# Three-hop graph convolution followed by multi-head edge attention with segment softmax

A Trainium2 kernel in raw Bass, and a series of changes to it. Each change is traced through the code, then its result is given.

The kernel ranks the edges by source and destination with one-hot matmuls, scatters them as records to DRAM, and then runs three hops of weighted neighbour sums, each followed by a dense layer. A layer norm, a projection and an attention stage over 416 chunks of 128 edges come after the hops. In the attention scoring loop the PE transposes keys, encodes edge features and looks up node rows; ACT applies ReLU and copies small columns; the vector engine builds one-hots, multiplies and reduces per head. Every engine has its own instruction stream, and explicit semaphores with cumulative counts order the reuse of PSUM banks and of small rotating SBUF slots such as `encr`, `prod` and `onehotb`.

## The inputs

The reference program's inputs, by name, type and shape:

~~~text
x: float32 [3125, 256]
src: int32 [50000]
dst: int32 [50000]
edge_attr_3: float32 [50000, 3]
edge_weight: float32 [50000]
L0_gnn_Wn: float32 [3, 256, 256]
L0_gnn_bn: float32 [3, 256]
L0_gnn_Ws: float32 [3, 256, 256]
L0_gnn_bs: float32 [3, 256]
L1_gnn_W: float32 [256, 256]
L1_gnn_a_src: float32 [8, 32]
L1_gnn_a_dst: float32 [8, 32]
L1_gnn_edge_W: float32 [256, 3]
L1_gnn_edge_b: float32 [256]
L1_gnn_bias: float32 [256]
~~~

## The kernel

This version passes the check below. Parts that the changes do not touch are left out, as marked.

~~~python
from contextlib import ExitStack
import numpy as np
import concourse.bass as bass
from concourse import mybir
F32 = mybir.dt.float32
BF16 = mybir.dt.bfloat16
I32 = mybir.dt.int32
ALU = mybir.AluOpType
ACT = mybir.ActivationFunctionType
X = mybir.AxisListType.X
P = 128
SHIFT = 7
N = 3125
D = 256
E = 50000
HOPS = 3
HEADS = 8
HD = D // HEADS
EF = 3
NW = 26
HI = 32
USED = (N + P - 1) // P
EP = 125
EC = E // EP
U = 8
NC = 416
assert EP * EC == E and EC % U == 0 and NC % 16 == 0 and NC % U == 0 and NW % 2 == 0
assert NC >= (E + USED * (P - 1)) // P and NW * P >= N
REC = 8
HX = D + HEADS
NB = NC // 16
LAG = 2
BIG = 1.0e38
EPS = 1e-5
def build(nc, x, src, dst, edge_attr, edge_weight, Wn, bn, Ws, bs, W, a_src, a_dst, edge_W, edge_b, bias, out,
          debug=()):
    dbg = dict(debug)
    with ExitStack() as ctx:
        def sb(name, shape, dt=F32, where=ctx):
            return where.enter_context(nc.sbuf_tensor(name, shape, dt))
        def sem(name):
            return ctx.enter_context(nc.semaphore(name))
        def dram(name, shape):
            return nc.dram_tensor(name, shape, F32, kind="Internal").ap()
# ... lines 45 to 74 left out
        TERMS = 2 * EP + P
# ... lines 76 to 86 left out
        BW = HOPS * D
# ... lines 88 to 113 left out
        stg = sb("stg", [P, 2, 2 * D])
        stgT = sb("stgT", [P, 2, 2 * D])
        elu = sb("elu", [P, 2, 2 * D])
        gath = sb("gath", [P, U, D])
        idx = sb("idx", [P, U], I32)
        onehot = sb("onehot", [P, 4, P])
        val = sb("val", [P, 4, HX])
        parts12 = acc[:, :, :].rearrange("p w d -> p (w d)").bitcast(BF16)
        h_parts = [parts12[:, i * NW * HX:(i + 1) * NW * HX].rearrange("p (w d) -> p w d", w=NW) for i in range(2)]
        h_parts.append(recs[0][:, :, :].rearrange("p c k -> p (c k)").bitcast(BF16)[:, 0:NW * HX]
                       .rearrange("p (w d) -> p w d", w=NW))
        encr = elu[:, :, :].rearrange("p a (s d) -> p (a s) d", s=2)
        prod = stg[:, :, :].rearrange("p a (s d) -> p (a s) d", s=2)
        eaT = stgT[0:36, :, :].rearrange("p s d -> p (s d)").bitcast(BF16)[:, 0:8 * P].rearrange("p (s d) -> p s d", s=2)
        onehotb = sb("onehotb", [P, 4, P], BF16)
        stat = sb("stat", [P, NW, 4])
        s_sb = sb("s_sb", [P, NC, HEADS])
        dot = sb("dot", [P, NC, HEADS])
        sde = sb("sde", [P, NC, HEADS])
        alT = recs[0][:, 0:NC, :].rearrange("p (b c) k -> p b (c k)", b=NB)
        ends = sb("ends", [P, NB, 4])
        brk = acc[:, :, :].rearrange("p w d -> p (w d)")[:, 0:NB * (P + 1)]
        x0f = x0[:, :, :].rearrange("p w d -> p (w d)")
        el = x0f[0:HEADS, 0:8 * NC].rearrange("h (k c) -> h k c", k=8)
        eh = x0f[0:HEADS, 8 * NC:12 * NC].rearrange("h (c b k) -> h c b k", c=16, k=4)
# ... lines 139 to 141 left out
        bank = [ctx.enter_context(nc.psum_tensor(f"bank{i}", [P, 512], F32)) for i in range(8)]
        s_const = sem("consts_made")
        s_lane = sem("iota_made")
        s_in = sem("edges_loaded")
        s_w = sem("weight_block_loaded")
        s_wT_pe = sem("weight_transposed")
        s_wT = sem("weight_stored")
        s_small = sem("small_weights_loaded")
        s_rec = sem("records_built")
        s_fill = sem("rows_prefilled")
        s_keys = sem("keys_split")
        s_oh = sem("onehots_built")
        s_hist = sem("histogram_done")
        s_d = sem("vector_step")
        s_hd = sem("histogram_step")
        s_cum = sem("window_starts_summed")
        s_base = sem("base_table_made")
        s_win = sem("windows_counted")
        s_seed = sem("table_seeded")
        s_hiT = sem("window_onehot_transposed")
        s_hiTs = sem("window_onehot_stored")
        s_row = sem("keys_broadcast")
        s_tab = sem("table_copied")
        s_look = sem("table_read")
        s_upd = sem("table_updated")
        s_rank = sem("ranks_taken")
# ... lines 168 to 217 left out
        def nodes(t, cols=None):
            return t.rearrange("(w p) d -> p w d", p=P)
        def windows(engine, row, c, n):
            return nc.values_load_multi_w_load_instructions(
                row[0:1, bass.ds(c, n)], engines=(engine,), min_val=0, max_val=NW - 1,
                skip_runtime_bounds_check_because="a count of the USED windows, less one")[1]
        groups = EC // U
        def split(eng, parts, full, sem_, q):
            for i in range(3):
                nc.vector.tensor_copy(parts[i], full).then_inc(sem_, 1)
                eng.wait_ge(sem_, q + 2 * i + 1)
                if i < 2:
                    nc.vector.tensor_tensor(full, full, parts[i], ALU.subtract).then_inc(sem_, 1)
                    eng.wait_ge(sem_, q + 2 * i + 2)
        def turn(k):
            return k if k < HOPS else k + 1
        FULLW = N // P
        zero_tile = ohlo[:, 0:NC * REC * 2 // P, :].bitcast(F32).rearrange("p a b -> p (a b)")
        LN_STEPS = 6
        AL_ENDS = 6
        AL_CARRY = 17
        dotT = dot[:, :, :].rearrange("p (b c) h -> p b (c h)", b=NB)
        sdeT = sde[:, :, :].rearrange("p (b c) h -> p b (c h)", b=NB)
        brk3 = brk.rearrange("p (b e) -> p b e", b=NB)
        block = ctx.enter_context(nc.Block())
        @block.sync
        def _(sp):
            sp.dma_start(src_i[0:EP, :], src.rearrange("(p c) -> p c", c=EC)).then_inc(s_in, 16)
            sp.dma_start(dst_i[0:EP, :], dst.rearrange("(p c) -> p c", c=EC)).then_inc(s_in, 16)
            sp.dma_start(w_in[0:EP, :], edge_weight.rearrange("(p c) -> p c", c=EC)).then_inc(s_in, 16)
            sp.dma_start(ea_in[0:EP, :, :], edge_attr.rearrange("(p c) k -> p c k", c=EC)).then_inc(s_in, 16)
            for m in range(2 * HOPS + 1):
                if m >= 1:
                    sp.wait_ge(s_wT_pe, m)
                mat = W if m == 2 * HOPS else (Wn, Ws)[m % 2][m // 2]
                sp.dma_start(wraw[:, :, :], mat.rearrange("(a p) k -> p a k", p=P)).then_inc(s_w, 16)
            for k in range(HOPS):
                sp.dma_start(bias2[0:1, k, :], bn[k:k + 1, :]).then_inc(s_small, 16)
                sp.dma_start(bias2[1:2, k, :], bs[k:k + 1, :]).then_inc(s_small, 16)
            with nc.allow_non_contiguous_dma(reason="three short columns"):
                sp.dma_start(ew4[0:EF, :], edge_W.rearrange("o k -> k o")).then_inc(s_small, 16)
            sp.dma_start(ew4[EF:EF + 1, :], edge_b.rearrange("(a o) -> a o", a=1)).then_inc(s_small, 16)
            for t, v in ((asrc_b, a_src.rearrange("(a h) d -> a (h d)", a=1)),
                         (adst_b, a_dst.rearrange("(a h) d -> a (h d)", a=1)),
                         (bias_b, bias.rearrange("(a o) -> a o", a=1))):
                sp.dma_start(t[:, :], v.broadcast_to([P, D])).then_inc(s_small, 16)
            sp.wait_ge(s_split, 6)
            for a in range(3):
                sp.dma_start(bias6[2 * a:2 * a + 2, :, :], b_parts[:, a, :, :]).then_inc(s_small, 16)
            sp.wait_ge(s_split, 11)
            for a in range(3):
                for b in range(3):
                    r0 = 4 * (3 * a + b)
                    sp.dma_start(ew36[r0:r0 + 4, :], ew_parts[:, b, :]).then_inc(s_small, 16)
            sp.wait_ge(s_fill, 1)
            for r in rows_dram:
                sp.dma_start(r.rearrange("(p c) k -> p (c k)", p=P), zero_tile).then_inc(s_fill, 16)
            for q in s_scat:
                sp.wait_ge(q, 16 * EC)
            sp.wait_ge(s_tab, EC + 2)
            for k in range(2):
                sp.dma_start(recs[k][:, 0:NC, :], rows_dram[k].rearrange("(p c) k -> p c k", p=P)).then_inc(s_back, 16)
            sp.wait_ge(s_x0z, 2)
            for t in (x0, hcur):
                sp.dma_start(t[:, 0:FULLW, 0:D], x[0:FULLW * P, :].rearrange("(w p) d -> p w d", p=P)).then_inc(s_x, 16)
                sp.dma_start(t[0:N - FULLW * P, FULLW, 0:D], x[FULLW * P:N, :]).then_inc(s_x, 16)
            for k in range(HOPS - 1):
                sp.wait_ge(s_new, NW * (k + 1))
                sp.dma_start(nodes(h_dram[k]), hcur[:, :, :]).then_inc(s_hst, 16)
            sp.wait_ge(s_new, NW * (HOPS + 1))
            sp.dma_start(nodes(hh_dram), x0[:, :, 0:D]).then_inc(s_hst, 16)
            sp.wait_ge(s_ln, LN_STEPS + 2)
            sp.dma_start(nodes(ss_dram), s_src[:, :, :]).then_inc(s_hst, 16)
            sp.wait_ge(s_al, AL_ENDS)
            sp.dma_start(edge_dram, ends[:, :, :].rearrange("p b k -> p (b k)")).then_inc(s_end, 16)
            sp.wait_ge(s_end, 16)
            sp.dma_start(eh[:, :, :, :].rearrange("h c b k -> h c (b k)"),
                         edge_dram.rearrange("(c h) k -> h c k", h=HEADS)).then_inc(s_end, 16)
            sp.wait_ge(s_al, AL_CARRY)
            sp.dma_start(carry_dram, eo[:, :, :, :].rearrange("h c b k -> h (c b k)")).then_inc(s_end, 16)
# ... lines 298 to 306 left out
        def _(pool):
# ... lines 308 to 316 left out
            pool.affine_select(out=triu[:, :], in_=ones[:, :], compare_op=ALU.is_gt, fill=0.0, base=0,
                               pattern=[[1, P]], channel_multiplier=-1).then_inc(s_lane, 1)
            pool.wait_ge(s_fill, 1 + 32)
            pool.wait_ge(s_rec, 6)
            for k in range(2):
                with pool.Fori(0, groups // 2) as t:
                    for h in range(2):
                        g = 2 * t + h
                        pool.wait_ge(s_leave, g + groups * k + 1)
                        pool.wait_ge(s_pos, g + groups * k + 1)
                        pool.nop(nofuse=True)
                        for j in range(U):
# ... lines 329 to 333 left out
            def gather(p, t, table, ring, first):
                for j in range(U):
                    if ring is not None and not first:
                        pool.wait_ge(s_mm, ring * NC + (t - 1) * U + j + 1)
                        pool.nop(nofuse=True)
                    if j % 4 == 0:
                        pool.wait_ge(s_idx, p * (2 * NC // U + 2) + 2 * t + j // 4 + 1)
                        pool.nop(nofuse=True)
                    o = gath[:, j, :] if ring is not None else gath[:, j, 0:HEADS]
                    pool.indirect_dma_start(
                        out=o, out_offset=None, in_=table,
                        in_offset=bass.IndirectOffsetOnAxis(ap=idx[:, j:j + 1], axis=0)).then_inc(s_g[j], 16)
            for k in range(HOPS):
                if k >= 1:
                    pool.wait_ge(s_hst, 16 * k)
                gather(k, 0, x if k == 0 else h_dram[k - 1], k, k == 0)
                with pool.Fori(1, NC // U) as t:
                    gather(k, t, x if k == 0 else h_dram[k - 1], k, False)
            pool.wait_ge(s_hst, 16 * (HOPS + 1))
            pool.nop(nofuse=True)
            with pool.Fori(0, NC // U) as t:
# ... lines 355 to 359 left out
        def _(pe):
            pe.wait_ge(s_const, 4)
            for m in range(2 * HOPS + 1):
                pe.wait_ge(s_w, 16 * (m + 1))
                if m >= 2:
                    pe.wait_ge(s_wT, m - 1)
                for a in range(2):
                    for b in range(2):
                        i = pe.transpose(bank[m % 2][:, b * D + a * P:b * D + (a + 1) * P],
                                         wraw[:, a, b * P:(b + 1) * P], identf[:, :])
                i.then_inc(s_wT_pe, 1)
            for k in range(2):
                def count(t, start, stop):
                    for j in range(U):
                        c = t * U + j
                        if j == 0:
                            pe.wait_ge(s_oh, k * (groups + 1) + t + 2)
                        i = pe.matmul(bank[0][0:HI, 0:P], ohhi[0:EP, bass.ds(c, 1), :].rearrange("p c k -> p (c k)"),
                                      ohlo[0:EP, bass.ds(c, 1), :].rearrange("p c k -> p (c k)"),
                                      start=start and j == 0, stop=stop and j == U - 1, skip_group_check=True)
                    return i
                pe.wait_ge(s_wT, 2 * HOPS + 1)
                count(0, True, False)
                with pe.Fori(1, groups - 1) as t:
                    count(t, False, False)
                count(groups - 1, False, True).then_inc(s_hist, 1)
                pe.wait_ge(s_hd, 10 * k + 4)
                pe.matmul(bank[1][0:HI, 0:1], triu[0:HI, 0:HI], small[:, 2:3], start=True, stop=True).then_inc(s_cum, 1)
                pe.wait_ge(s_hd, 10 * k + 9)
                pe.matmul(bank[1][0:1, 0:NC], ones[0:USED, 0:1], started[0:USED, :], start=True,
                          stop=True).then_inc(s_win, 1)
                if k:
                    pe.wait_ge(s_tab, EC // 2 + 1)
                pe.matmul(bank[2][0:HI, 0:P], identf[0:HI, 0:HI], table0[:, :], start=True, stop=False,
                          skip_group_check=True).then_inc(s_seed, 1)
                def spread(t, s, n, cold):
                    h, rows = bank[3 + s][0:HI, :], bank[5 + s]
                    if not cold:
                        pe.wait_ge(s_hiTs, n - 1)
                    for j in range(4):
                        pe.matmul(h[:, j * EP:(j + 1) * EP],
                                  ohhi[0:EP, bass.ds(t * U + 4 * s + j, 1), :].rearrange("p c k -> p (c k)"),
                                  identb[0:EP, 0:EP], start=True, stop=True, skip_group_check=True)
                    yield
                    if not cold:
                        pe.wait_ge(s_rank, n - 1)
                    pe.wait_ge(s_kst, n + 2 * k + 1)
                    for j in range(4):
                        i = pe.transpose(rows[0:EP, j * EP:(j + 1) * EP],
                                         kst[0:EP, 4 * s + j:4 * s + j + 1].broadcast_to([EP, EP]),
                                         identf[0:EP, 0:EP])
                    i.then_inc(s_row, 1)
                    yield
                def rank_step(t, first, last=False):
                    for s in range(2):
                        n = 2 * (groups * k + t) + s
                        pe.wait_ge(s_hiTs, n + 1)
                        if not first:
                            pe.wait_ge(s_rank, n - 1)
                        ahead = iter(()) if last and s else spread(t + s, 1 - s, n + 1, first and s == 0)
                        for half in range(2):
                            pe.wait_ge(s_tab, (EC // 2 + 1) * k + U // 2 * t + 2 * s + half + 1)
                            for j in (2 * half, 2 * half + 1):
                                pe.matmul(bank[7 * s][0:EP, j * P:(j + 1) * P], ohhiT[:, 4 * s + j, :],
                                          table[:, half, :], start=True, stop=True,
                                          skip_group_check=True).then_inc(s_look, 1)
                            for j in (2 * half, 2 * half + 1):
                                c = t * U + 4 * s + j
# ... lines 428 to 438 left out
                rank_step(groups - 1, False, True)
            pe.wait_ge(s_rank, 4 * groups)
            def sum_chunks(k, t, first):
                for j in range(U):
                    n = k * NC + t * U + j
                    pe.wait_ge(s_g[j], 16 * (turn(k) * (NC // U) + t + 1))
                    pe.wait_ge(s_oneh, n + 1)
                    if not (first and j < 4):
                        pe.wait_ge(s_add, n - 3)
                    pe.matmul(bank[j % 4][:, 0:D], onehot[:, j % 4, :], gath[:, j, :], start=True,
                              stop=True).then_inc(s_mm, 1)
            def dense(k, t, first):
                parts = 4 if k < HOPS else 2
                for s in range(2):
                    n = k * NW + 2 * t + s
                    pe.wait_ge(s_stg, n + 1)
                    if not first:
                        pe.wait_ge(s_stTs, n - 1)
                    for q in range(parts):
                        i = pe.transpose(bank[4 + s][:, q * P:(q + 1) * P], stg[:, s, q * P:(q + 1) * P], identf[:, :])
                    i.then_inc(s_stT, 1)
                for s in range(2):
                    n = k * NW + 2 * t + s
                    pe.wait_ge(s_stTs, n + 1)
                    if not first:
                        pe.wait_ge(s_new, n - 1)
                    for q in range(parts):
                        i = pe.matmul(bank[6 + s][:, 0:D], stgT[:, s, q * P:(q + 1) * P],
                                      wT[:, 2 * k + q // 2, q % 2, :], start=q == 0, stop=k == HOPS and q == parts - 1)
                    if k < HOPS:
                        i = pe.matmul(bank[6 + s][:, 0:D], onesb[:, :], bias6[:, k, :], start=False, stop=True)
                    i.then_inc(s_lin, 1)
# ... lines 471 to 481 left out
            def transpose_features(g, s):
                pe.wait_ge(s_fst, g + 1)
                pe.wait_ge(s_fsl, g + 1)
                pe.nop(nofuse=True)
                for j in range(4):
                    i = pe.transpose(bank[s][0:36, 0:2 * P].bitcast(BF16)[:, j * P:(j + 1) * P], fst[:, 4 * s + j, 0:36],
                                     identb[:, :])
                i.then_inc(s_eaT, 1)
            def score(t, first):
                ws = windows(mybir.EngineType.PE, win_next, t * U, U) if not first else (
                    (None, *windows(mybir.EngineType.PE, win_next, 1, U - 1)))
                for j in range(U):
                    n = t * U + j
                    if not (first and j < 2):
                        pe.wait_ge(s_oneh, HOPS * NC + n - 1)
                    pe.transpose(bank[2 + j % 2][:, 0:P // 2].bitcast(BF16), fst[:, j, 36:37].broadcast_to([P, P]),
                                 identb[:, :]).then_inc(s_lrow, 1)
                    if j % 4 == 0:
                        pe.wait_ge(s_eaTs, 2 * t + j // 4 + 1)
                    if not (first and j < 2):
                        pe.wait_ge(s_relu, n - 1)
                    pe.matmul(bank[4 + j % 2][:, 0:D], eaT[:, j // 4, (j % 4) * P:(j % 4 + 1) * P], ew36[:, :],
                              start=True, stop=True).then_inc(s_enc, 1)
                    if not (first and j == 0):
                        look_up(n - 1, (j - 1) % U, ws[j], first and 1 <= j < 3)
                    if j % 4 == 1:
                        transpose_features(2 * t + j // 4 + 1, 1 - j // 4)
            def look_up(n, j, w, cold):
                pe.wait_ge(s_oneh, HOPS * NC + n + 1)
                if not cold:
                    pe.wait_ge(s_em, (HOPS - 1) * NW + n - 1)
                    pe.wait_ge(s_sde, n - 1)
                for i in range(3):
                    mm = pe.matmul(bank[6 + j % 2][:, 0:HX], onehotb[:, j % 4, :],
                                   h_parts[i][:, bass.ds(w, 1), :].rearrange("p c k -> p (c k)"),
                                   start=i == 0, stop=i == 2)
                mm.then_inc(s_hd_, 1)
            pe.wait_ge(s_split, 22)
            transpose_features(0, 0)
            score(0, True)
            with pe.Fori(1, NC // U) as t:
                score(t, False)
            look_up(NC - 1, U - 1, windows(mybir.EngineType.PE, win_next, NC, 1)[0], False)
# ... lines 525 to 535 left out
            def attend(t):
                for j in range(U):
                    n = HOPS * NC + t * U + j
                    pe.wait_ge(s_val, t * U + j + 1)
                    pe.wait_ge(s_vx, t * U + j + 1)
                    pe.wait_ge(s_oneh, NC + n + 1)
                    pe.wait_ge(s_add, n - 3)
                    pe.matmul(bank[4 + j % 4][:, 0:HX], onehot[:, j % 4, :], val[:, j % 4, :], start=True,
                              stop=True).then_inc(s_mm, 1)
            with pe.Fori(0, NC // U) as t:
                attend(t)
        @block.scalar
        def _(act):
            for m in range(2 * HOPS + 1):
                act.wait_ge(s_wT_pe, m + 1)
                nc.scalar.copy(wT[:, m, :, :].rearrange("p a o -> p (a o)"), bank[m % 2][:, :]).then_inc(s_wT, 1)
            for k in range(2):
                act.wait_ge(s_seed, k + 1)
                nc.scalar.copy(table[:, 0, :], bank[2][0:HI, 0:P]).then_inc(s_tab, 1)
                def stage(c, j):
                    nc.scalar.copy(kst[0:EP, j:j + 4], key_f[0:EP, bass.ds(c, 4)]).then_inc(s_kst, 1)
                stage(0, 0)
                stage(4, 4)
                def step(t):
                    for j in range(U):
                        n = EC * k + t * U + j
                        if j % 4 == 0:
                            g = 2 * (groups * k + t) + j // 4
                            act.wait_ge(s_row, g + 1)
                            if k > 0 or not isinstance(t, int):
                                act.wait_ge(s_look, n - 4)
                            nc.scalar.copy(ohhiT[:, j:j + 4, :],
                                           bank[3 + j // 4][0:HI, 0:4 * EP].rearrange("p (a e) -> p a e", a=4)).then_inc(s_hiTs, 1)
                        if j % 4 == 2:
                            act.wait_ge(s_eq, 5 * (2 * (groups * k + t) + j // 4) + 4)
                            act.nop(nofuse=True)
                            stage((t + 1) * U + j - 2, j - 2)
                        if j % 2:
                            act.wait_ge(s_upd, EC // 2 * k + U // 2 * t + j // 2 + 1)
                            nc.scalar.copy(table[:, (j // 2 + 1) % 2, :], bank[2][0:HI, 0:P]).then_inc(s_tab, 1)
                step(0)
                with act.Fori(1, groups) as t:
                    step(t)
            def dense(k, t):
                parts = 4 if k < HOPS else 2
                for s in range(2):
                    n = k * NW + 2 * t + s
                    act.wait_ge(s_stT, n + 1)
                    nc.scalar.copy(stgT[:, s, 0:parts * P], bank[4 + s][:, 0:parts * P]).then_inc(s_stTs, 1)
                if k < HOPS - 1:
                    for s in range(2):
                        n = k * NW + 2 * t + s
                        act.wait_ge(s_em, n + 1)
                        nc.scalar.activation(elu[:, s, 0:D], bank[6 + s][:, 0:D], ACT.Relu).then_inc(s_ea, 1)
                        nc.scalar.activation(elu[:, s, D:2 * D], elu[:, s, D:2 * D], ACT.Exp).then_inc(s_ea, 1)
            def stage_idx(p, t, h, first=False):
                if not (first and p == 0):
                    for j in range(4 * h, 4 * h + 4):
                        act.wait_ge(s_g[j], 16 * (p * (NC // U) + t))
                    act.nop(nofuse=True)
                if p == HOPS and not first:
                    nc.scalar.copy(s_sb[:, bass.ds((t - 1) * U + 4 * h, 4), :],
                                   gath[:, 4 * h:4 * h + 4, 0:HEADS]).then_inc(s_ss, 1)
                r, col = (recs[0], 1) if p < HOPS else (recs[1], 0)
                nc.scalar.copy(idx[:, 4 * h:4 * h + 4],
                               r[:, bass.ds(t * U + 4 * h, 4), col].bitcast(I32)).then_inc(s_idx, 1)
            act.wait_ge(s_back, 32)
            act.wait_ge(s_lo7, 2)
# ... lines 604 to 616 left out
            def stage_recs(c, j):
                e = recs[1][:, bass.ds(c, 4), 2:8].bitcast(BF16)
                nc.scalar.copy(fst[:, j:j + 4, 36], lo_s[:, bass.ds(c, 4)]).then_inc(s_fsl, 1)
                for a in range(3):
                    i = nc.scalar.copy(fst[:, j:j + 4, 12 * a:12 * a + 12].rearrange("p c (b f) -> p c b f", b=3),
                                       e[:, :, 4 * a:4 * a + 4].unsqueeze(2).broadcast_to([P, 4, 3, 4]))
                i.then_inc(s_fst, 1)
# ... lines 624 to 627 left out
            def keep_s_dst(n, j):
                act.wait_ge(s_hd_, n + 1)
                act.nop(nofuse=True)
                nc.scalar.copy(sde[:, bass.ds(n, 1), :].rearrange("p c h -> p (c h)"),
                               bank[6 + j % 2][:, D:HX]).then_inc(s_sde, 1)
            def store_features(g, s):
                act.wait_ge(s_eaT, g + 1)
                nc.scalar.copy(eaT[:, s, :], bank[s][0:36, 0:2 * P].bitcast(BF16)).then_inc(s_eaTs, 1)
            def score(t):
                for j in range(U):
                    n = t * U + j
                    act.wait_ge(s_enc, n + 1)
                    if not (isinstance(t, int) and j < 4):
                        act.wait_ge(s_em, (HOPS - 1) * NW + n - 3)
                    nc.scalar.activation(encr[:, j % 4, :], bank[4 + j % 2][:, 0:D], ACT.Relu).then_inc(s_relu, 1)
                    if not (isinstance(t, int) and j == 0):
                        keep_s_dst(n - 1, (j - 1) % U)
                    if j % 4 == 2:
                        store_features(2 * t + j // 4 + 1, 1 - j // 4)
                    if j % 4 == 3:
                        stage_recs((t + 1) * U + j - 3, j - 3)
                        stage_idx(HOPS, t + 1, j // 4)
            store_features(0, 0)
            score(0)
            with act.Fori(1, NC // U) as t:
                score(t)
            keep_s_dst(NC - 1, U - 1)
            for i in range(2 * NB):
                act.wait_ge(s_alT, i + 1)
                nc.scalar.copy((alT if i < NB else dotT)[:, i % NB, :], bank[i % 2][:, 0:P]).then_inc(s_alTs, 1)
            for b in range(NB):
                act.wait_ge(s_mx, b + 1)
# ... lines 660 to 665 left out
            def attend(t):
                for j in range(U):
                    n = t * U + j
                    act.wait_ge(s_mm, HOPS * NC + n - 3)
                    act.nop(nofuse=True)
                    nc.scalar.copy(val[:, j % 4, D:HX], s_sb[:, bass.ds(n, 1), :].rearrange("p c h -> p (c h)")
                                   ).then_inc(s_vx, 1)
                    if j % 4 == 3:
                        stage_idx(HOPS + 1, t + 1, j // 4)
# ... lines 675 to 682 left out
        def _(dve):
            v = nc.vector
            v.memset(zero_tile, 0.0).then_inc(s_fill, 1)
            dve.wait_ge(s_lane, 7)
            v.tensor_copy(iota_f[:, :], iota_i[:, :]).then_inc(s_const, 1)
            v.tensor_copy(iota_b[:, :], iota_i[:, 0:P]).then_inc(s_const, 1)
            v.tensor_copy(lane_f[:, :], lane_i[:, :]).then_inc(s_const, 1)
            v.tensor_copy(identb[:, :], identf[:, :]).then_inc(s_const, 1)
            v.memset(key_f[0:EP, EC:EC + U], 0.0).then_inc(s_const, 1)
            v.memset(earlier[0:EP, 0:EP], 1.0).then_inc(s_const, 1)
# ... lines 693 to 707 left out
            dve.wait_ge(s_rec, 7)
            dve.wait_ge(s_fill, 33)
            for k in range(2):
                key = (src_i, dst_i)[k]
                if k:
                    dve.wait_ge(s_upd, EC // 2)
                    dve.wait_ge(s_row, 2 * groups)
                v.tensor_copy(key_f[0:EP, 0:EC], key[0:EP, :]).then_inc(s_keys, 1)
                v.tensor_scalar(lo_i[0:EP, :], key[0:EP, :], P - 1, None, ALU.bitwise_and).then_inc(s_keys, 1)
# ... lines 717 to 734 left out
                dve.wait_ge(s_hist, k + 1)
                v.tensor_copy(hist[:, :], bank[0][0:HI, 0:P]).then_inc(s_hd, 1)
                dve.wait_ge(s_hd, q + 1)
                v.tensor_reduce(small[:, 0:1], hist[:, :], X, ALU.add).then_inc(s_hd, 1)
# ... lines 739 to 820 left out
            def sum_chunks(k, t):
# ... lines 822 to 826 left out
                for j in range(U):
# ... lines 828 to 833 left out
                    if k < HOPS:
                        v.tensor_scalar(onehot[:, j % 4, :], iota_f[:, 0:P], lo_s[:, bass.ds(c, 1)],
                                        recs[0][:, bass.ds(c, 1), 2], ALU.is_equal, ALU.mult).then_inc(s_oneh, 1)
                    else:
                        v.tensor_scalar(onehot[:, j % 4, :], iota_f[:, 0:P], lo_s[:, bass.ds(c, 1)], None,
                                        ALU.is_equal).then_inc(s_oneh, 1)
                        dve.wait_ge(s_g[j], 16 * (turn(k) * (NC // U) + t + 1))
                        v.tensor_tensor(val[:, j % 4, 0:D].rearrange("p (h d) -> p h d", h=HEADS),
                                        gath[:, j, :].rearrange("p (h d) -> p h d", h=HEADS),
                                        s_sb[:, bass.ds(c, 1), :].rearrange("p c h -> p (c h)").unsqueeze(2)
                                        .broadcast_to([P, HEADS, HD]), ALU.mult).then_inc(s_val, 1)
                    if not (isinstance(t, int) and j < LAG):
                        add(k, n - LAG, (j - LAG) % U, ws[j])
            def add(k, n, j, w):
                wide = D if k < HOPS else HX
                b = bank[j % 4] if k < HOPS else bank[4 + j % 4]
                dve.wait_ge(s_mm, n + 1)
                dve.wait_ge(s_add, n) if not (isinstance(n, int) and n == 0) else None
                a = acc[:, bass.ds(w, 1), 0:wide].rearrange("p c d -> p (c d)")
                v.tensor_tensor(a, a, b[:, 0:wide], ALU.add).then_inc(s_add, 1)
            def dense(k, t, first):
                parts = 2 if k < HOPS else 1
                for s in range(2):
                    w = 2 * t + s
                    n = k * NW + w
                    if not first:
                        dve.wait_ge(s_stT, n - 1)
                    if k < HOPS:
                        v.tensor_copy(stg[:, s, 0:D], acc[:, bass.ds(w, 1), 0:D].rearrange("p c d -> p (c d)")
                                      ).then_inc(s_d, 1)
                        v.tensor_copy(stg[:, s, D:2 * D], hcur[:, bass.ds(w, 1), :].rearrange("p c d -> p (c d)")
                                      ).then_inc(s_stg, 1)
                    else:
                        v.tensor_copy(stg[:, s, 0:D], hcur[:, bass.ds(w, 1), :].rearrange("p c d -> p (c d)")
                                      ).then_inc(s_stg, 1)
                for s in range(2):
                    w = 2 * t + s
                    n = k * NW + w
                    h = hcur[:, bass.ds(w, 1), :].rearrange("p c d -> p (c d)")
                    y = bank[6 + s][:, 0:D]
                    xw = x0[:, bass.ds(w, 1), 0:D].rearrange("p c d -> p (c d)")
                    dve.wait_ge(s_lin, n + 1)
                    if k < HOPS - 1:
                        if not first:
                            dve.wait_ge(s_new, n - 1)
                        v.tensor_scalar(elu[:, s, D:2 * D], y, 0.0, None, ALU.min).then_inc(s_em, 1)
                    elif k == HOPS - 1:
                        v.tensor_tensor(h, xw, y, ALU.add).then_inc(s_new, 1)
                    else:
                        v.tensor_copy(xw, y).then_inc(s_new, 1)
                if k < HOPS - 1:
                    for s in range(2):
                        w = 2 * t + s
                        n = k * NW + w
                        dve.wait_ge(s_ea, 2 * n + 2)
                        v.scalar_tensor_tensor(out=hcur[:, bass.ds(w, 1), :].rearrange("p c d -> p (c d)"),
                                               in0=elu[:, s, D:2 * D], scalar=-1.0, in1=elu[:, s, 0:D],
                                               op0=ALU.add, op1=ALU.add).then_inc(s_new, 1)
            def layer_norm(q, r):
# ... lines 893 to 905 left out
                v.tensor_scalar(var, var, 1.0 / D, EPS, ALU.mult, ALU.add).then_inc(s_ln, 1)
                dve.wait_ge(s_sq, 1 if q == 0 else 2)
                v.reciprocal(inv, root).then_inc(s_ln, 1)
                dve.wait_ge(s_ln, q + 5)
# ... lines 910 to 913 left out
            for k in range(HOPS):
                if k:
                    dve.wait_ge(s_hst, 16 * k)
                v.memset(acc[:, :, :], 0.0).then_inc(s_clr, 1)
                dve.wait_ge(s_clr, k + 1)
                sum_chunks(k, 0)
                with dve.Fori(1, NC // U) as t:
                    sum_chunks(k, t)
                ws = windows(mybir.EngineType.DVE, win_late[0], NC, LAG)
                for n in range(LAG):
                    add(k, k * NC + NC - LAG + n, U - LAG + n, ws[n])
                dve.wait_ge(s_add, NC * (k + 1))
                dense(k, 0, k == 0)
                with dve.Fori(1, NW // 2) as t:
                    dense(k, t, False)
            dve.wait_ge(s_new, HOPS * NW)
            R = 3 * 2 * groups + HOPS * NW
            layer_norm(0, R)
            R += 2
            dense(HOPS, 0, False)
            with dve.Fori(1, NW // 2) as t:
                dense(HOPS, t, False)
            dve.wait_ge(s_new, (HOPS + 1) * NW)
            h4 = x0[:, :, 0:D]
            pr = acc[:, :, 0:D]
# ... lines 939 to 952 left out
            v.tensor_copy(full, recs[1][:, 0:NC, 3:7]).then_inc(s_split, 1)
            dve.wait_ge(s_split, 12)
            rb = recs[1][:, 0:NC, 2:8].bitcast(BF16)
            split(dve, [rb[:, :, 4 * i:4 * i + 4] for i in range(3)], full, s_split, 12)
            v.tensor_copy(lo_s[:, NC:NC + U], lo_s[:, NC - U:NC]).then_inc(s_lo7, 1)
            dve.wait_ge(s_lo7, 3)
            dve.wait_ge(s_hst, 16 * (HOPS + 1))
            split(dve, [h_parts[i][:, :, :] for i in range(3)], x0[:, :, :], s_split, 17)
            def score(t):
                for j in range(U):
                    n = t * U + j
                    cold = isinstance(t, int)
                    dve.wait_ge(s_lrow, n + 1)
                    if not (cold and j < 4):
                        dve.wait_ge(s_hd_, n - 3)
                    v.tensor_scalar(onehotb[:, j % 4, :], bank[2 + j % 2][:, 0:P // 2].bitcast(BF16), lane_f[:, 0:1], None,
                                    ALU.is_equal).then_inc(s_oneh, 1)
                    if not (cold and j < 2):
                        multiply(n - 2, (j - 2) % U)
                    if not (cold and j < 3):
                        take_dot(n - 3, (j - 3) % U)
            def multiply(n, j):
                dve.wait_ge(s_relu, n + 1)
                dve.wait_ge(s_sde, n + 1)
                v.tensor_tensor(prod[:, j % 4, :], encr[:, j % 4, :], bank[6 + j % 2][:, 0:D],
                                ALU.mult).then_inc(s_em, 1)
            def take_dot(n, j):
                dve.wait_ge(s_em, (HOPS - 1) * NW + n + 1)
                v.tensor_reduce(dot[:, bass.ds(n, 1), :].rearrange("p c h -> p (c h)"),
                                prod[:, j % 4, :].rearrange("p (h d) -> p h d", h=HEADS), X, ALU.add).then_inc(s_dot, 1)
            score(0)
            with dve.Fori(1, NC // U) as t:
                score(t)
            take_dot(NC - 3, (NC - 3) % U)
            for n in range(NC - 2, NC):
                multiply(n, n % U)
                take_dot(n, n % U)
            dve.wait_ge(s_dot, NC)
            dve.wait_ge(s_sde, NC)
            dve.wait_ge(s_ss, 2 * NC // U)
            al, do, sd = (z[:, :, :].rearrange("p c h -> p (c h)") for z in (s_sb, dot, sde))
            v.tensor_tensor(al, al, sd, ALU.add).then_inc(s_al, 1)
            dve.wait_ge(s_al, 1)
            v.tensor_tensor(al, al, do, ALU.add).then_inc(s_al, 1)
            dve.wait_ge(s_al, 2)
            v.scalar_tensor_tensor(out=al, in0=al, scalar=0.2, in1=al, op0=ALU.mult, op1=ALU.max).then_inc(s_al, 1)
# ... lines 999 to 1002 left out
            dve.wait_ge(s_lo, 10)
            v.tensor_copy(sde[:, :, :], lo_si[:, :].bitcast(F32).unsqueeze(2).broadcast_to([P, NC, HEADS])).then_inc(s_al, 1)
            dve.wait_ge(s_alTs, 2 * NB)
            K = dotT
# ... lines 1007 to 1040 left out
            dve.wait_ge(s_al, 12)
            v.tensor_tensor_scan(o_, p_, last, -BIG, ALU.add, ALU.max).then_inc(s_al, 1)
            v.memset(k0, 1.0).then_inc(s_al, 1)
            dve.wait_ge(s_al, 14)
# ... lines 1045 to 1052 left out
            v.tensor_scalar(k0, k0, -BIG, None, ALU.mult).then_inc(s_x0z, 1)
            v.memset(last, 0.0).then_inc(s_x0z, 1)
            dve.wait_ge(s_x0z, 8)
            v.tensor_tensor(last[:, 1:NC], cont[:, 1:NC], o_[:, 0:NC - 1], ALU.add).then_inc(s_x0z, 1)
            v.tensor_scalar(last[:, 0:1], cont[:, 0:1], 1.0, None, ALU.mult).then_inc(s_x0z, 1)
            v.tensor_tensor(p_[:, 0:NC - 1], k0[:, 0:NC - 1], sing[:, 1:NC], ALU.add).then_inc(s_x0z, 1)
            v.tensor_scalar(p_[:, NC - 1:NC], k0[:, NC - 1:NC], 1.0, None, ALU.mult).then_inc(s_x0z, 1)
            dve.wait_ge(s_x0z, 12)
            v.tensor_copy(eo[:, :, :, 0], last.rearrange("h (b c) -> h c b", c=16)).then_inc(s_al, 1)
            v.tensor_copy(eo[:, :, :, 1], p_.rearrange("h (b c) -> h c b", c=16)).then_inc(s_al, 1)
            dve.wait_ge(s_end, 16 * (3 + 16))
# ... lines 1064 to 1115 left out
_INS = ['x', 'src', 'dst', 'edge_attr_3', 'edge_weight', 'L0_gnn_Wn', 'L0_gnn_bn', 'L0_gnn_Ws', 'L0_gnn_bs',
        'L1_gnn_W', 'L1_gnn_a_src', 'L1_gnn_a_dst', 'L1_gnn_edge_W', 'L1_gnn_edge_b', 'L1_gnn_bias']
def kernel(**inputs):
# ... lines 1119 to 1122 left out
    for name in _INS:
        a = np.ascontiguousarray(inputs[name])
        arrays[f"in_{name}"] = a
        args.append(nc.dram_tensor(f"in_{name}", a.shape, mybir.dt.from_np(a.dtype), kind="ExternalInput").ap())
    out = nc.dram_tensor("out_0", (N, D), F32, kind="ExternalOutput").ap()
# ... lines 1128 to 1131 left out
~~~

## The check

Each version is built for the chip and then run in the instruction-level simulator with its race detector on. The run must end, and the outputs must be finite and agree with the reference within bounds. A version can fail by a data race (a PSUM bank conflict among them), a semaphore race, a deadlock, NaN or inf, wrong values, a read of memory that it has not written, or a refusal by the build. The simulator fills memory that was never written with NaN and refuses most reads of bytes that still belong to an earlier tile.

## Change 1, to the kernel above

This one passes the check and is taken as given; a later change starts from it.

~~~diff
--- before.py
+++ after.py
@@ -509,7 +509,7 @@
             def look_up(n, j, w, cold):
                 pe.wait_ge(s_oneh, HOPS * NC + n + 1)
                 if not cold:
-                    pe.wait_ge(s_em, (HOPS - 1) * NW + n - 1)
+                    pe.wait_ge(s_dot, n - 1)
                     pe.wait_ge(s_sde, n - 1)
                 for i in range(3):
                     mm = pe.matmul(bank[6 + j % 2][:, 0:HX], onehotb[:, j % 4, :],
~~~

## Change 2, on top of change 1

~~~diff
--- before.py
+++ after.py
@@ -123,7 +123,7 @@
         h_parts.append(recs[0][:, :, :].rearrange("p c k -> p (c k)").bitcast(BF16)[:, 0:NW * HX]
                        .rearrange("p (w d) -> p w d", w=NW))
         encr = elu[:, :, :].rearrange("p a (s d) -> p (a s) d", s=2)
-        prod = stg[:, :, :].rearrange("p a (s d) -> p (a s) d", s=2)
+        prod = stg[:, 1, :].rearrange("p (s d) -> p s d", s=2)
         eaT = stgT[0:36, :, :].rearrange("p s d -> p (s d)").bitcast(BF16)[:, 0:8 * P].rearrange("p (s d) -> p s d", s=2)
         onehotb = sb("onehotb", [P, 4, P], BF16)
         stat = sb("stat", [P, NW, 4])
@@ -638,7 +638,7 @@
                     n = t * U + j
                     act.wait_ge(s_enc, n + 1)
                     if not (isinstance(t, int) and j < 4):
-                        act.wait_ge(s_em, (HOPS - 1) * NW + n - 3)
+                        act.wait_ge(s_dot, n - 3)
                     nc.scalar.activation(encr[:, j % 4, :], bank[4 + j % 2][:, 0:D], ACT.Relu).then_inc(s_relu, 1)
                     if not (isinstance(t, int) and j == 0):
                         keep_s_dst(n - 1, (j - 1) % U)
@@ -923,6 +923,8 @@
                 for n in range(LAG):
                     add(k, k * NC + NC - LAG + n, U - LAG + n, ws[n])
                 dve.wait_ge(s_add, NC * (k + 1))
+                if k:
+                    dve.wait_ge(s_hst, 16 * k)
                 dense(k, 0, k == 0)
                 with dve.Fori(1, NW // 2) as t:
                     dense(k, t, False)
@@ -974,16 +976,15 @@
             def multiply(n, j):
                 dve.wait_ge(s_relu, n + 1)
                 dve.wait_ge(s_sde, n + 1)
-                v.tensor_tensor(prod[:, j % 4, :], encr[:, j % 4, :], bank[6 + j % 2][:, 0:D],
+                v.tensor_tensor(prod[:, j % 2, :], encr[:, j % 4, :], bank[6 + j % 2][:, 0:D],
                                 ALU.mult).then_inc(s_em, 1)
             def take_dot(n, j):
                 dve.wait_ge(s_em, (HOPS - 1) * NW + n + 1)
                 v.tensor_reduce(dot[:, bass.ds(n, 1), :].rearrange("p c h -> p (c h)"),
-                                prod[:, j % 4, :].rearrange("p (h d) -> p h d", h=HEADS), X, ALU.add).then_inc(s_dot, 1)
+                                prod[:, j % 2, :].rearrange("p (h d) -> p h d", h=HEADS), X, ALU.add).then_inc(s_dot, 1)
             score(0)
             with dve.Fori(1, NC // U) as t:
                 score(t)
-            take_dot(NC - 3, (NC - 3) % U)
             for n in range(NC - 2, NC):
                 multiply(n, n % U)
                 take_dot(n, n % U)
~~~

The change shrinks `prod` to two slots in `stg[:, 1, :]`, guards `encr` with `s_dot`, adds an `s_hst` wait before `dense`, and removes the `take_dot(NC - 3, ...)` after the loop. Two things are to be checked: whether each `prod` slot is reduced before `multiply` rewrites it, and whether `take_dot` runs once for every chunk so that `s_dot` reaches `NC`.

`multiply(n - 2)` writes `prod` slot n % 2, last filled for chunk n - 4. It waits for `s_sde` at n - 1, which `keep_s_dst(n - 2)` raises after `look_up(n - 2)`, and that look-up waits for `s_dot` at n - 3, the reductions 0 to n - 4. Inside the loop each slot is reduced before its rewrite. The added `s_hst` wait repeats a threshold from the top of the hop and holds nothing.

`take_dot(n - 3, ...)` is issued in the loop for n = 3 to 415: five calls in `score(0)` and 51 × 8 in the `Fori`, 413 in all, for chunks 0 to 412. The tail reduces chunks 414 and 415. Chunk 413 is multiplied in step 415 and never reduced.

`look_up(NC - 1, ...)` needs `s_dot` at 414, which the reduction of chunk 414 supplies, so the tail runs through. `s_dot` then rests at 415 while `dve.wait_ge(s_dot, NC)` asks for 416. The vector steps that raise `s_al` stand behind that wait, so `sp.wait_ge(s_al, AL_ENDS)` never gets its 6.

Verdict: it deadlocks.

Result: the version deadlocked.

~~~text
DeadlockException: Deadlock detected!
simulate(): machine quiescent with 52 timeline(s) still parked — deadlock:
  core 0 I-116: parked on SemWait { wait: SyncWait { sync_type: semaphore, id: 171, ant_name: Some("alpha_step"), wait_mode: sem_ge_imm, wait_value: Some(6), wait_reg: None }, receive_overhead_ns: 0 }
  core 0 I-2831: parked on DeviceAcquire { device: Engine { engine: PE, component: WAIT_STAGE }, role: OTHER, parts: DeviceParts { mask: 65535, mode: 0 } }
  core 0 I-2831: parked on SemWait { wait: SyncWait { sync_type: semaphore, id: 171, ant_name: Some("alpha_step"), wait_mode: sem_ge_imm, wait_value: Some(4), wait_reg: None }, receive_overhead_ns: 29 }
  core 0 I-2832: parked on DeviceAcquire { device: Engine { engine: PE, component: WAIT_STAGE }, role: OTHER, parts: DeviceParts { mask: 65535, mode: 0 } }
[cut]
~~~

## Change 3, to the kernel above

~~~diff
--- before.py
+++ after.py
@@ -968,9 +968,7 @@
                     v.tensor_scalar(onehotb[:, j % 4, :], bank[2 + j % 2][:, 0:P // 2].bitcast(BF16), lane_f[:, 0:1], None,
                                     ALU.is_equal).then_inc(s_oneh, 1)
                     if not (cold and j < 2):
-                        multiply(n - 2, (j - 2) % U)
-                    if not (cold and j < 3):
-                        take_dot(n - 3, (j - 3) % U)
+                        take_dot(n - 2, (j - 2) % U)
             def multiply(n, j):
                 dve.wait_ge(s_relu, n + 1)
                 dve.wait_ge(s_sde, n + 1)
~~~

In the vector engine's `score`, the calls to `multiply(n - 2)` and `take_dot(n - 3)` after each one-hot are replaced by one call to `take_dot(n - 2)`. Two things are to be checked: whether `take_dot` runs exactly once per chunk over loop and tail, and whether each chunk's product is written to `prod` and counted in `s_em` before `take_dot` waits for it.

The loop now calls `take_dot(n - 2, ...)` for n = 2 to 415, which is 414 calls for chunks 0 to 413. The tail still holds `take_dot(NC - 3, ...)` and then reduces 414 and 415. That makes 417 calls for 416 chunks, with chunk 413 reduced twice; this fault lies behind the loop.

`s_em` enters scoring at 52, 26 windows from each of the first two `dense` passes. Only `multiply` raises it from here, and the calls that remain are the tail's two, for chunks 414 and 415. In step 2 of `score(0)`, `take_dot(0)` waits for 52 + 1 = 53. The Trainium skill's page "PSUM — Partial Sum Buffer" gives the vector queue as strict FIFO, so the tail's products cannot pass the waiting reduction: the engine waits for its own later instruction.

The other queues close up behind it. In PE step 3 `look_up(2)` also waits for `s_em` at 53, `s_hd_` stays at 2, and ACT's `keep_s_dst(2)` asks for 3. Nothing can raise `s_em`, which is a deadlock.

Verdict: it deadlocks.

Result: the version deadlocked.

~~~text
DeadlockException: Deadlock detected!
simulate(): machine quiescent with 8 timeline(s) still parked — deadlock:
  Core 0: DVE waits for an instruction of its own.
  The program has branches, so an instruction said to be still to come may never run.
  Core 0: DVE is stuck at I-6333 (TensorReduce, kernel.py:979): elu_min (Sem157) is 52 and must be >= 53. DVE I-6497 (TensorTensor, kernel.py:975) would add 1, but comes 69 instructions after this wait, on the same engine; 1 more instruction would add to it.
  Core 0: PL is stuck at I-651 (EventSemaphore, just before kernel.py:343): indices_staged (Sem130) is 320 and must be >= 321. ACT I-3596 (TensorCopy, kernel.py:600) would add 1, but comes 9 instructions after I-3584, where ACT is stuck; 9 more instructions would add to it.
[cut]
~~~

## Change 4, to the kernel above

~~~diff
--- before.py
+++ after.py
@@ -962,6 +962,8 @@
                 for j in range(U):
                     n = t * U + j
                     cold = isinstance(t, int)
+                    if not (cold and j < 2):
+                        multiply(n - 2, (j - 2) % U)
                     dve.wait_ge(s_lrow, n + 1)
                     if not (cold and j < 4):
                         dve.wait_ge(s_hd_, n - 3)
~~~

The change adds a call to `multiply(n - 2, (j - 2) % U)` at the top of each step from n = 2 on in the vector engine's `score`, before the `s_lrow` wait. Two things are to be checked: whether `s_em` advances by one per chunk, as the waits on it count, and whether `encr` and `bank[6 + j % 2]` hold chunk n - 2 whenever `multiply(n - 2)` reads them.

From n = 2 on, each step issues `multiply(n - 2)` twice, before the `s_lrow` wait and after the one-hot, and each call ends in `.then_inc(s_em, 1)`. Chunk 0 alone takes `s_em` from 52 to 54, so the threshold of `take_dot(1)` is met without chunk 1's product.

`look_up(2)` rewrites `bank[6]` after `s_em` at 53, `s_sde` at 1 and the one-hot of chunk 2. The first `multiply(0)` and the one-hot behind it suffice, so the PE may write while the second `multiply(0)` still reads. This is a second fault.

Both calls in step 2 of `score(0)` write `prod[:, 0, :]`, a part of `stg`. The second waits for `s_relu` and `s_sde` at 1, already seen by the first. The `s_lrow` wait between them leads back to the one-hot of chunk 0 only. No wait covers the first call's increment, so the two writes race. This is met first, directly behind the one-hot that `look_up(2)` must still receive. Both calls read the same operands, so this pair alone would store one product twice.

Verdict: it fails with a data race.

Result: the version failed with a data race.

~~~text
RaceCondition: Single-core race (core 0)
WRITE(stg) without proper synchronization with prior op WRITE(stg) which is DVE instruction #4789, but this WRITE is only synchronized with DVE instructions through #4787.
Prior Instruction I-6332 : DVE TensorTensor wait:S[s_dst_copied]>=1 out=[dt.float32@stg_set:[[1024, 128], [1, 256]]] in=[dt.float32@elu_set:[[1024, 128], [1, 256]], dt.float32@bank6_set:[[512, 128], [1, 256]]] op=AluOpType.mult  update:S[elu_min]++1
Current Instruction I-6337 : DVE TensorTensor wait:S[s_dst_copied]>=1 out=[dt.float32@stg_set:[[1024, 128], [1, 256]]] in=[dt.float32@elu_set:[[1024, 128], [1, 256]], dt.float32@bank6_set:[[512, 128], [1, 256]]] op=AluOpType.mult  update:S[elu_min]++1
~~~
